# A change to a kernel

A Trainium2 kernel in raw Bass. Each change is traced through the code before it is run; then its result is given, and at the end why.

## The inputs

From the reference program:

~~~python
kernel_name = 'mk_gnn_resnorm_d4_gnn_r8_54fa87'
~~~

The reference program's inputs, by name, type and shape:

~~~text
x: float32 [12500, 96]
src: int32 [200000]
dst: int32 [200000]
edge_attr_32: float32 [200000, 32]
edge_weight: float32 [200000]
L0_gnn_mW1: float32 [128, 96]
L0_gnn_mb1: float32 [96]
L0_gnn_mW2: float32 [96, 96]
L0_gnn_mb2: float32 [96]
L0_gnn_gW1: float32 [128, 96]
L0_gnn_gb1: float32 [96]
L0_gnn_gW2: float32 [96, 1]
L0_gnn_gb2: float32 [1]
L0_gnn_uW1: float32 [192, 96]
L0_gnn_ub1: float32 [96]
L0_gnn_uW2: float32 [96, 96]
L0_gnn_ub2: float32 [96]
L0_gnn_ln_g: float32 [96]
L0_gnn_ln_b: float32 [96]
L2_gnn_W1: float32 [96, 96]
L2_gnn_b1: float32 [96]
L2_gnn_W2: float32 [96, 96]
L2_gnn_b2: float32 [96]
L2_gnn_bn_gamma: float32 [96]
L2_gnn_bn_beta: float32 [96]
L2_gnn_bn_mean: float32 [96]
L2_gnn_bn_var: float32 [96]
L3_gnn_mlp_w: float32 [96, 192]
L3_gnn_mlp_b: float32 [96]
~~~

## The kernel

This version passes the check below. Parts that the changes do not touch are left out, as marked.

~~~python
import concourse.bass as bass
from concourse import mybir
from contextlib import ExitStack
N = 12500
F = 96
EF = 32
E = 200000
P = 128
EPS = 1e-5
NB = 100
NREAL = -(-N // P)
NPAD = NB * P
BINS = NREAL + 1
BINS_DVE = BINS - NB // 2
COPIES = 8
TPM = 1568
EPAD = P * TPM
TILES = 1664
assert (E + 127 * NREAL) // P <= TILES and TILES % P == 0 and EPAD - E >= P and TPM % 8 == 0
TCH = TILES // P
TCOL = TILES + 8
HALF = 4
HALVES = TILES // HALF
PAIRS = HALVES // 2
STAGES = HALVES + 2
MW = 98
CH = 4
CHUNKS = NB // CH
def build(nc, a, out):
    f32, i32, bf16 = mybir.dt.float32, mybir.dt.int32, mybir.dt.bfloat16
    ALU = mybir.AluOpType
    ACT = mybir.ActivationFunctionType
    AX = mybir.AxisListType
    DVE = mybir.EngineType.DVE
    SPE = mybir.EngineType.SP
    ds = bass.ds
    ctx = ExitStack()
    with ctx:
        def sb(name, shape, dt=f32):
            return ctx.enter_context(nc.sbuf_tensor(name, shape, dt))
        def sem(name):
            return ctx.enter_context(nc.semaphore(name))
        table0 = nc.dram_tensor("table0", (NPAD, 2 * F), f32).ap()
        table = {i: nc.dram_tensor(f"table{i}", (NPAD, F), f32).ap() for i in (2, 3, 4)}
        copy = [nc.dram_tensor(f"copy{i}", (NPAD + P, F), f32).ap() for i in range(COPIES)]
        tile_dram = nc.dram_tensor("tile_dram", (2 * TCH, P), i32).ap()
        X = sb("X", [P, NB, F])
        AGG = sb("AGG", [P, NB, MW])
        BIG = sb("BIG", [P, NB * F])
        MD = sb("MD", [P, 3, TCOL])
        tile_row = sb("tile_row", [1, 2 * TILES], i32)
        G = sb("G", [P, 8, 2 * F])
        Z = sb("Z", [P, 8, 2 * F])
        H = sb("H", [P, 8, 2 * F + 1])
        M = sb("M", [P, 8, MW])
        S = sb("S", [P, 8, P])
        CT = sb("CT", [P, 8, P])
        EA = CT[0:EF, :, :]
# ... lines 59 to 69 left out
        ident = sb("ident", [P, P])
# ... lines 71 to 79 left out
        first = sb("first", [P, 8])
# ... lines 81 to 88 left out
        W0 = sb("W0", [F + 1, 2 * F])
        WE = sb("WE", [EF, 2 * F])
# ... lines 91 to 107 left out
        Gf = G[:, :, :].rearrange("p a b -> p (a b)")
        Zf = Z[:, :, :].rearrange("p a b -> p (a b)")
        Hf = H[:, :, :].rearrange("p a b -> p (a b)")
        AS = Gf[:, 0:CH * 97].rearrange("p (k f) -> p k f", k=CH)
        XS = Gf[:, 512:512 + CH * F].rearrange("p (k f) -> p k f", k=CH)
        AT = Zf[0:F + 1, 0:CH * P]
        XT = Zf[0:F + 1, 512:1024]
        GT = Zf[0:F, 1024:1536]
        UT = Hf[0:F + 1, 0:512]
        YT = Hf[0:F, 512:1024]
        DIAG = Zf[:, 0:8 * P].rearrange("p (t e) -> p t e", e=P)
        SAME = Hf[:, 0:8 * P].rearrange("p (t e) -> p t e", e=P)
        MSG = Gf[:, 0:8 * F].rearrange("p (t f) -> p t f", f=F)
# ... lines 121 to 125 left out
        ROWS = BIG[:, 0:3 * TCH * P].rearrange("p (k c e) -> p k c e", k=3, e=P)
        ROWI = BIG[:, 3 * TCH * P:5 * TCH * P].bitcast(i32).rearrange("p (k c e) -> p k c e", k=2, e=P)
        AC = AGG[:, :, :].rearrange("p b f -> p (b f)")[:, 0:NB * F].rearrange("p (b f) -> p b f", f=F)
        TX = BIG[:, :].rearrange("p (b f) -> p b f", f=F)
        Af = AGG[:, :, 0:F]
        T0X = [Zf[0:F + 1, 0:256], Zf[0:F + 1, 256:512]]
        T0S = [Gf[:, 0:384], Gf[:, 384:768]]
        LOADS = 29
        PS = [ctx.enter_context(nc.psum_tensor(f"bank{i}", [P, 512], f32)) for i in range(8)]
        seg_bank = [PS[0], PS[1]]
        z_bank = [[PS[2], PS[3]], [PS[4], PS[5]]]
        s_load = sem("s_load")
        s_pm = sem("s_pm")
        const_ready = sem("const_ready")
        dve_step = sem("dve_step")
# ... lines 141 to 148 left out
        rows_f = sem("rows_f")
        rows_t = sem("rows_t")
        md_ready = sem("md_ready")
        s_xt = [sem("s_xt0"), sem("s_xt1")]
        t0_mm = sem("t0_mm")
        t0_ev = sem("t0_ev")
        s_t0 = [sem("s_t00"), sem("s_t01")]
        idx_staged = sem("idx_staged")
        s_g = [[sem(f"s_g{p}_{h}") for h in range(2)] for p in range(5)]
        s_ea = [sem("s_ea0"), sem("s_ea1")]
# ... lines 159 to 169 left out
        pass_done = sem("pass_done")
        a_staged = sem("a_staged")
        x_staged = sem("x_staged")
        p_at = sem("p_at")
        p_xt = sem("p_xt")
        a_ev = sem("a_ev")
        x_ev = sem("x_ev")
        p_gt = sem("p_gt")
        g_ev = sem("g_ev")
        p_u = sem("p_u")
        u_ev = sem("u_ev")
        p_up = sem("p_up")
# ... lines 182 to 186 left out
        bc_done = sem("bc_done")
        same_ready = sem("same_ready")
        ct_done = sem("ct_done")
        ct_ev = sem("ct_ev")
        msg_done = sem("msg_done")
# ... lines 192 to 202 left out
        ones_row = sem("ones_row")
        hi_ready = sem("hi_ready")
        sgn_done = sem("sgn_done")
        hist_step = sem("hist_step")
# ... lines 207 to 210 left out
        def chain(eng, semaphore):
            count = [0]
            def step(ins):
                count[0] += 1
                ins.then_inc(semaphore, 1)
                eng.wait_ge(semaphore, count[0])
            return step
        def table_view(ap):
            return ap.rearrange("(p b) f -> p b f", p=P)
        def meta(k, t0, n):
            return MD[:, k, ds(t0, n)]
        def skewed(eng, total, parts):
            lags = max(lag for _, lag in parts)
            def round_(c):
                for part, lag in parts:
                    if not isinstance(c, int) or 0 <= c - lag < total:
                        part(c - lag)
            for c in range(lags):
                round_(c)
            with eng.Fori(lags, total) as c:
                round_(c)
            for c in range(total, total + lags):
                round_(c)
        def turn(p):
            return p if p == 0 else p - 1
        WEIGHTED = (False, True, False, False, True)
        @block.sync
        def _(sp):
            sp.dma_start(pm_dst, a["dst"].rearrange("(p t) -> p t", p=P)).then_inc(s_pm, 16)
            loads = [
                (X[:, :, :], a["x"]),
                (W0[0:F, 0:F], a["gW1"][0:F, :]), (W0[0:F, F:2 * F], a["mW1"][0:F, :]),
                (W0[F:F + 1, 0:F], a["gb1"].unsqueeze(0)), (W0[F:F + 1, F:2 * F], a["mb1"].unsqueeze(0)),
                (WE[:, 0:F], a["gW1"][F:F + EF, :]), (WE[:, F:2 * F], a["mW1"][F:F + EF, :]),
                (gw2[:, :], a["gW2"].rearrange("f a -> (a f)").partition_broadcast(P)),
                (gb2[:, :], a["gb2"].partition_broadcast(P)),
                (W2a[0:F, :], a["mW2"]), (W2a[F:F + 1, :], a["mb2"].unsqueeze(0)),
                (U1x[:, :], a["uW1"][0:F, :]), (U1g[:, :], a["uW1"][F:2 * F, :]),
                (U2[0:F, :], a["uW2"]), (U2[F:F + 1, :], a["ub2"].unsqueeze(0)),
                (lng[:, :], a["ln_g"].partition_broadcast(P)), (lnb[:, :], a["ln_b"].partition_broadcast(P)),
                (C1[:, :], a["W1"]), (C2[:, :], a["W2"]), (b2r[:, :], a["b2"].partition_broadcast(P)),
                (L3x[0:F, :], a["mlp_wT"][0:F, :]), (L3x[F:F + 1, :], a["mlp_b"].unsqueeze(0)),
                (L3g[:, :], a["mlp_wT"][F:2 * F, :]),
            ] + [(vec[:, i:i + 1], a[n].unsqueeze(1)) for i, n in enumerate(("ub1", "b1", "bn_gamma", "bn_beta", "bn_mean", "bn_var"))]
            for o, i in loads:
                sp.dma_start(o, i).then_inc(s_load, 16)
            assert len(loads) == LOADS
            with sp.Fori(0, NB // 4) as i:
                for h in range(2):
                    sp.wait_ge(t0_mm, i * 2 + h + 1)
                    sp.nop(nofuse=True)
                    sp.dma_start(T0X[h][0:F, :], a["xT"][:, ds(i * 512 + h * 256, 256)]).then_inc(s_xt[h], 16)
            sp.wait_ge(trow_out, 1)
            sp.dma_start(tile_dram, tp_i[:, :]).then_inc(s_trow, 16)
            sp.wait_ge(s_trow, 16)
            sp.dma_start(tile_row[0:1, :], tile_dram.rearrange("(o c) p -> o (c p)", o=1)).then_inc(s_trow, 16)
            sp.wait_ge(s_trow, 32)
            with sp.Fori(0, PAIRS) as i:
                _, first = nc.values_load_multi_w_load_instructions(
                    tile_row[0:1, ds(i * 8 + TILES, 8)], engines=[SPE], min_val=0, max_val=EPAD - P,
                    skip_runtime_bounds_check_because="DVE clamps the first edge to EPAD - 128")
                for h in range(2):
                    sp.wait_ge(z_mm, i * 2 + h + 1)
                    sp.nop(nofuse=True)
                    for u in range(HALF):
                        sp.dma_start(EA[:, HALF * h + u, :], a["eaT"][:, ds(first[HALF * h + u], P)]).then_inc(s_ea[h], 16)
            for k in range(COPIES):
                sp.wait_ge(s_sc[k], 16 * PAIRS)
            for k in range(COPIES):
                if k >= 2:
                    sp.wait_ge(copy_added, k - 1)
                sp.dma_start((AC, TX)[k % 2], table_view(copy[k][0:NPAD, :])).then_inc(s_back[k % 2], 16)
            for p, on_chip in ((2, TX), (3, TX), (4, X[:, :, :])):
                sp.wait_ge(x_ready, p)
                sp.dma_start(table_view(table[p]), on_chip).then_inc(s_table, 16)
            sp.wait_ge(x_ready, 5)
            sp.dma_start(out, X[:, :, :]).then_inc(s_out, 16)
            sp.wait_ge(s_out, 16)
        @block.gpsimd
        def _(pool):
# ... lines 291 to 309 left out
            def gathers(p, src_table, width):
                with pool.Fori(0, PAIRS) as i:
                    for h in range(2):
                        pool.wait_ge(idx_staged, i * 2 + (STAGES * turn(p) + h + 1))
                        if p == 0:
                            pool.wait_ge(z_added, i * 2 + h + 1)
                        else:
                            pool.wait_ge(seg_done, i * 2 + (HALVES * turn(p) + h + 1))
                        pool.nop(nofuse=True)
                        for u in range(HALF * h, HALF * h + HALF):
                            pool.indirect_dma_start(
                                out=G[:, u, 0:width], out_offset=None, in_=src_table,
                                in_offset=bass.IndirectOffsetOnAxis(ap=idx_st[:, u:u + 1], axis=0)).then_inc(s_g[p][h], 16)
            def stage_agg(first, width):
                def part(k):
                    pool.wait_ge(p_at, k + first + 1)
                    pool.tensor_copy(AS[:, :, 0:width], AGG[:, ds(k * CH, CH), 0:width]).then_inc(a_staged, 1)
                return part
            def stage_x(first):
                def part(k):
                    pool.wait_ge(p_xt, k + first + 1)
                    pool.tensor_copy(XS[:, :, :], X[:, ds(k * CH, CH), :]).then_inc(x_staged, 1)
                return part
            for h in range(2):
                pool.wait_ge(s_t0[h], 16 * (NB // 4))
            pool.wait_ge(t0_mm, NB // 2 + 2)
            gathers(0, table0, 2 * F)
            pool.wait_ge(pass_done, 1)
            skewed(pool, CHUNKS, [(stage_x(0), 1), (stage_agg(0, F + 1), 0)])
            pool.wait_ge(s_zero, 16 * 2 * COPIES)
            with pool.Fori(0, PAIRS) as i:
                for h in range(2):
# ... lines 342 to 348 left out
            for p in (2, 3, 4):
# ... lines 350 to 352 left out
                gathers(p, table[p], F)
                pool.wait_ge(pass_done, p)
                if p == 2:
                    skewed(pool, CHUNKS, [(stage_agg(CHUNKS, F), 0)])
                if p == 4:
                    skewed(pool, CHUNKS, [(stage_agg(2 * CHUNKS, F), 0), (stage_x(CHUNKS), 0)])
        @block.tensor
        def _(pe):
            mm = nc.tensor.matmul
            for s in (t0_mm, bc_done, ct_done, msg_done):
                pe.sem_inc(s, 2)
            pe.sem_inc(seg_done, 2)
            pe.sem_inc(z_mm, 2)
            for s in (p_at, p_xt, p_gt, p_u, p_up):
                pe.sem_inc(s, 1)
            pe.wait_ge(s_load, 16 * LOADS)
            pe.wait_ge(ones_row, 1)
            with pe.Fori(0, NB // 4) as i:
                for h in range(2):
                    pe.wait_ge(s_xt[h], i * 16 + 16)
                    pe.wait_ge(t0_ev, i * 2 + h + 1)
                    for k in range(2):
                        last = mm(z_bank[0][h][:, k * 192:(k + 1) * 192], T0X[h][:, k * P:(k + 1) * P], W0[:, :], start=True, stop=True)
                    last.then_inc(t0_mm, 1)
            pe.wait_ge(cnt_ready, 1)
            pe.wait_ge(sgn_done, BINS - BINS_DVE)
            mm(PS[6][:, 0:BINS], ones[:, :], cnt[:, :], start=True, stop=True).then_inc(tot_ready, 1)
            pe.wait_ge(tiles_known, 1)
            nc.tensor.transpose(PS[7][0:2 * TCH, 0:P], tcol[:, 0:2, :].rearrange("p a c -> p (a c)"), ident[:, :]).then_inc(tcol_t, 1)
            for c in range(TCH):
                pe.wait_ge(rows_f, 1)
# ... lines 384 to 388 left out
            def z_half(i, h):
                pe.wait_ge(s_ea[h], i * 64 + 64)
                pe.wait_ge(z_added, i * 2 + h + 1)
                for u in range(HALF):
                    last = mm(z_bank[h][u // 2][:, (u % 2) * 192:(u % 2) * 192 + 192], EA[:, HALF * h + u, :], WE[:, :], start=True, stop=True)
                last.then_inc(z_mm, 1)
            def seg_half(p, i, h, width):
                if p == 0:
                    pe.wait_ge(m_ready, i * 2 + h + 1)
                else:
                    pe.wait_ge(s_g[p][h], i * 64 + 64)
                pe.wait_ge(s_ready, i * 2 + (HALVES * turn(p) + h + 1))
                pe.wait_ge(agg_added, i * 8 + (TILES * turn(p) + 4 * h + 4))
                for u in range(HALF):
                    rhs = M[:, HALF * h + u, :] if p == 0 else G[:, HALF * h + u, 0:F]
                    last = mm(seg_bank[h][:, u * P:u * P + width], S[:, HALF * h + u, :], rhs, start=True, stop=True)
                last.then_inc(seg_done, 1)
            pe.wait_ge(md_ready, TCH)
            pe.wait_ge(t0_ev, NB // 2 + 2)
            z_half(0, 0)
            z_half(0, 1)
            with pe.Fori(0, PAIRS - 1) as i:
# ... lines 411 to 415 left out
            seg_half(0, PAIRS - 1, 1, MW)
            def transpose_agg(first, width):
                def part(k):
                    pe.wait_ge(a_staged, k + first + 1)
                    pe.wait_ge(a_ev, k + first + 1)
                    for j in range(CH):
                        last = nc.tensor.transpose(PS[2][0:width, j * P:(j + 1) * P], AS[:, j, 0:width], ident[:, :])
                    last.then_inc(p_at, 1)
                return part
            def transpose_x(first):
                def part(k):
                    pe.wait_ge(x_staged, k + first + 1)
                    pe.wait_ge(x_ev, k + first + 1)
                    for j in range(CH):
                        last = nc.tensor.transpose(PS[3][0:F, j * P:(j + 1) * P], XS[:, j, :], ident[:, :])
                    last.then_inc(p_xt, 1)
                return part
            def aggregated(k):
                pe.wait_ge(a_ev, k + 2)
                pe.wait_ge(g_ev, k + 1)
                mm(PS[4][0:F, :], W2a[:, :], AT, start=True, stop=True).then_inc(p_gt, 1)
            def update_hidden(k):
                pe.wait_ge(g_ev, k + 2)
                pe.wait_ge(x_ev, k + 2)
                pe.wait_ge(u_ev, k + 1)
                mm(PS[5][0:F, :], U1x[:, :], XT[0:F, :], start=True, stop=False)
                mm(PS[5][0:F, :], U1g[:, :], GT, start=False, stop=True).then_inc(p_u, 1)
            def update(k):
                pe.wait_ge(u_ev, k + 2)
                pe.wait_ge(h_done, k + 1)
                for j in range(CH):
                    last = mm(PS[6][:, j * F:(j + 1) * F], UT[:, j * P:(j + 1) * P], U2[:, :], start=True, stop=True)
                last.then_inc(p_up, 1)
            pe.wait_ge(ones_row, 2)
            skewed(pe, CHUNKS, [(update, 3), (update_hidden, 2), (aggregated, 1), (transpose_x(0), 1), (transpose_agg(0, F + 1), 0)])
            def spread(i, h):
                pe.wait_ge(diag_ready, i * 2 + h + 1)
                pe.wait_ge(same_ready, i * 2 + h + 1)
                for u in range(HALF * h, HALF * h + HALF):
                    last = mm(PS[h][:, (u % HALF) * P:(u % HALF + 1) * P], ones[:, :], DIAG[:, u, :], start=True, stop=True)
                last.then_inc(bc_done, 1)
            def messages(i, h, b):
                pe.wait_ge(same_ready, i * 2 + h + 3)
                pe.wait_ge(ct_ev, i * 2 + h + 1)
                for u in range(HALF * h, HALF * h + HALF):
                    last = mm(PS[2 + h][:, (u % HALF) * P:(u % HALF + 1) * P], S[:, u, :], SAME[:, u, :], start=True, stop=True)
                last.then_inc(ct_done, 1)
                pe.wait_ge(ct_ev, i * 2 + h + 3)
                pe.wait_ge(msg_ev, i * 2 + h + 1)
                for u in range(HALF * h, HALF * h + HALF):
                    last = mm(PS[4 + h][:, (u % HALF) * F:(u % HALF + 1) * F], CT[:, u, :],
                              X[:, ds(b[u], 1), :].rearrange("p b f -> p (b f)"), start=True, stop=True)
                last.then_inc(msg_done, 1)
            def tile_blocks(i):
                _, b = nc.values_load_multi_w_load_instructions(
                    tile_row[0:1, ds(i * 8, 8)], engines=[mybir.EngineType.PE], min_val=0, max_val=NREAL,
                    skip_runtime_bounds_check_because="the block of a tile is clamped to NREAL when it is computed")
                return b
# ... lines 474 to 485 left out
            def agg_pass(p):
                with pe.Fori(0, PAIRS) as i:
                    for h in range(2):
                        seg_half(p, i, h, F)
            agg_pass(2)
            def conv1(k):
                pe.wait_ge(a_ev, k + CHUNKS + 2)
                pe.wait_ge(z2_ev, k + 1)
                mm(PS[4][0:F, :], C1[:, :], AT[0:F, :], start=True, stop=True).then_inc(p_gt, 1)
            def conv2(k):
                pe.wait_ge(bn_ready, k + 2)
                pe.wait_ge(h_done, k + CHUNKS + 1)
                for j in range(CH):
                    last = mm(PS[6][:, j * F:(j + 1) * F], YT[:, j * P:(j + 1) * P], C2[:, :], start=True, stop=True)
                last.then_inc(p_up, 1)
            skewed(pe, CHUNKS, [(conv2, 2), (conv1, 1), (transpose_agg(CHUNKS, F), 0)])
            agg_pass(3)
            agg_pass(4)
            def output(k):
                pe.wait_ge(a_ev, k + 2 * CHUNKS + 2)
                pe.wait_ge(x_ev, k + CHUNKS + 2)
                pe.wait_ge(h_done, k + 2 * CHUNKS + 1)
                for j in range(CH):
                    mm(PS[6][:, j * F:(j + 1) * F], XT[:, j * P:(j + 1) * P], L3x[:, :], start=True, stop=False)
                    last = mm(PS[6][:, j * F:(j + 1) * F], AT[0:F, j * P:(j + 1) * P], L3g[:, :], start=False, stop=True)
                last.then_inc(p_up, 1)
            pe.wait_ge(ones_row, 3)
            skewed(pe, CHUNKS, [(output, 1), (transpose_agg(2 * CHUNKS, F), 0), (transpose_x(CHUNKS), 0)])
        @block.scalar
        def _(act):
            step = chain(act, act_step)
            act_fn = nc.scalar.activation
            act.sem_inc(t0_ev, 2)
            act.sem_inc(a_ev, 1)
            act.sem_inc(ct_ev, 2)
            act.sem_inc(msg_ev, 2)
            act.sem_inc(u_ev, 1)
            act.sem_inc(z2_ev, 1)
            def t0_half(i, h, again):
                act.wait_ge(t0_mm, i * 2 + h + 3)
                if again:
                    act.wait_ge(s_t0[h], i * 16)
                act_fn(T0S[h], z_bank[0][h][:, 0:384], ACT.Copy).then_inc(t0_ev, 1)
                act.wait_ge(t0_ev, i * 2 + h + 3)
                act.dma_start(table_view(table0)[:, ds(i * 4 + h * 2, 2), :].rearrange("p b f -> p (b f)"), T0S[h]).then_inc(s_t0[h], 16)
            act.wait_ge(hi_ready, 1)
            with act.Fori(0, BINS - BINS_DVE) as b:
                act_fn(hjunk_act, hi_f, ACT.Sign, bias=minus_bin[:, ds(b + BINS_DVE, 1)],
                       accum_out=cnt[:, ds(b + BINS_DVE, 1)]).then_inc(sgn_done, 1)
                act.wait_ge(sgn_done, b + 1)
            for h in range(2):
                t0_half(0, h, False)
            with act.Fori(1, NB // 4) as i:
                for h in range(2):
                    t0_half(i, h, True)
            act.wait_ge(const_ready, 12)
            step(act_fn(hgb2[:, :], gb2[:, :], ACT.Copy, scale=0.5))
            def stage(p, i, h):
                act.wait_ge(idx_staged, i * 2 + (STAGES * turn(p) + h)) if not (p == 0 and isinstance(i, int) and i == 0) else None
                act_fn(idx_st[:, HALF * h:HALF * h + HALF], meta(0, i * 8 + HALF * h, HALF), ACT.Copy).then_inc(idx_staged, 1)
            def gelu(i, h):
                act.wait_ge(z_added, i * 2 + h + 3)
                if not isinstance(i, int):
                    act.wait_ge(lin_ready, i * 2 + h - 1)
                    act.wait_ge(m_ready, i * 2 + h - 1)
                act_fn(H[:, HALF * h:HALF * h + HALF, 0:2 * F], Z[:, HALF * h:HALF * h + HALF, :], ACT.Gelu).then_inc(h_ready, 1)
            def gated(i, h):
                sl = slice(HALF * h, HALF * h + HALF)
                act.wait_ge(lin_ready, i * 2 + h + 1)
                act_fn(gth[:, sl], glin[:, sl], ACT.Tanh, bias=hgb2[:, :], scale=0.5).then_inc(th_ready, 1)
                act.wait_ge(th_ready, i * 2 + h + 1)
                act_fn(gate[:, sl], gth[:, sl], ACT.Identity, bias=half[:, :], scale=0.5).then_inc(gate_ready, 1)
                act.wait_ge(gate_ready, i * 2 + h + 1)
                act.wait_ge(seg_done, i * 2 + h + 1)
                for u in range(HALF * h, HALF * h + HALF):
                    last = act_fn(M[:, u, 0:F + 1], H[:, u, F:2 * F + 1], ACT.Copy, scale=gate[:, u:u + 1])
                last.then_inc(m_ready, 1)
# ... lines 563 to 583 left out
            def agg_copy(first, rows, freed, freed_first):
                def part(k):
                    act.wait_ge(p_at, k + first + 2)
                    act.wait_ge(freed, k + freed_first + 1)
                    act_fn(AT[0:rows, :], PS[2][0:rows, :], ACT.Copy).then_inc(a_ev, 1)
                return part
            def update_gelu(k):
                act.wait_ge(p_u, k + 2)
                act.wait_ge(p_up, k + 1)
                act_fn(UT[0:F, :], PS[5][0:F, :], ACT.Gelu, bias=vec[:, 0:1]).then_inc(u_ev, 1)
            skewed(act, CHUNKS, [(update_gelu, 2), (agg_copy(0, F + 1, p_gt, 0), 0)])
            sqrts = [0]
            def sqrt(o, i, scale, bias):
                sqrts[0] += 1
                act.wait_ge(var_ready, sqrts[0])
                act_fn(o, i, ACT.Sqrt, bias=bias, scale=scale).then_inc(act_sqrt, 1)
            def ln_sqrt():
                sqrt(stat[:, 2, :], stat[:, 1, :], 1.0 / F, eps[:, :])
            ln_sqrt()
            ln_sqrt()
            def ct_copy(i, h):
                act.wait_ge(ct_done, i * 2 + h + 3)
                act.wait_ge(msg_done, i * 2 + h + 1)
                act_fn(CT[:, HALF * h:HALF * h + HALF, :], PS[2 + h][:, :].rearrange("p (t e) -> p t e", e=P), ACT.Copy).then_inc(ct_ev, 1)
            def msg_copy(i, h, again):
                act.wait_ge(msg_done, i * 2 + h + 3)
                if again:
                    for u in range(HALF * h, HALF * h + HALF):
                        act.wait_ge(s_sc[u], i * 16)
                act_fn(MSG[:, HALF * h:HALF * h + HALF, :], PS[4 + h][:, 0:HALF * F].rearrange("p (t f) -> p t f", f=F), ACT.Copy).then_inc(msg_ev, 1)
# ... lines 614 to 621 left out
            def stagings(p):
                act.wait_ge(x_ready, p)
                for h in range(2):
                    act.wait_ge(idx_staged, STAGES * turn(p) + h)
                    act_fn(idx_st[:, HALF * h:HALF * h + HALF], meta(0, HALF * h, HALF), ACT.Copy).then_inc(idx_staged, 1)
                with act.Fori(0, PAIRS) as i:
                    for h in range(2):
                        act.wait_ge(s_g[p][h], i * 64 + 64)
                        stage(p, i + 1, h)
# ... lines 631 to 634 left out
            def conv1_bias(k):
                act.wait_ge(p_gt, k + CHUNKS + 2)
                act.wait_ge(lk_done, k + 1)
                act_fn(GT, PS[4][0:F, :], ACT.Identity, bias=vec[:, 1:2]).then_inc(z2_ev, 1)
            skewed(act, CHUNKS, [(conv1_bias, 1), (agg_copy(CHUNKS, F, p_gt, CHUNKS), 0)])
            stagings(3)
# ... lines 641 to 645 left out
        def _(dve):
# ... lines 647 to 650 left out
            dve.sem_inc(agg_added, 8)
            for s in (x_ev, g_ev, h_done, lk_done, bn_ready):
                dve.sem_inc(s, 1)
            v.memset(Zf[F:F + 1, 0:512], 1.0).then_inc(ones_row, 1)
            dve.wait_ge(const_ready, 12)
            step(v.tensor_copy(iota_row[:, :], iota_i[:, :]))
            step(v.tensor_copy(tile_id[:, :], tile_id_i[:, :]))
# ... lines 658 to 662 left out
            step(v.tensor_single_scalar(hi_i, pm_dst, 7, ALU.logical_shift_right))
            step(v.tensor_copy(hi_f, hi_i))
            dve.engine_nop().then_inc(hi_ready, 1)
            with dve.Fori(0, BINS_DVE) as b:
                v.tensor_scalar(hjunk, hi_f, iota_row[:, ds(b, 1)], None, ALU.is_equal, ALU.add,
                                accum_out=cnt[:, ds(b, 1)]).then_inc(hist_step, 1)
                dve.wait_ge(hist_step, b + 1)
            dve.engine_nop().then_inc(cnt_ready, 1)
            c, nt, ti, dg, one = (row_f[:, k, :] for k in range(5))
            step(v.memset(one, 1.0))
# ... lines 673 to 709 left out
            def blocks(col):
                _, b = nc.values_load_multi_w_load_instructions(
                    tile_row[0:1, ds(col, 8)], engines=[DVE], min_val=0, max_val=NREAL,
                    skip_runtime_bounds_check_because="the block of a tile is clamped to NREAL when it is computed")
                return b
            def one_hot(p, i, h, u):
                slot = HALF * h + u
                lo = meta(1, i * 8 + slot, 1)
                if WEIGHTED[p]:
                    ins = v.tensor_scalar(S[:, slot, :], iota_row[:, :], lo, meta(2, i * 8 + slot, 1), ALU.is_equal, ALU.mult)
                else:
                    ins = v.tensor_scalar(S[:, slot, :], iota_row[:, :], lo, None, ALU.is_equal)
                if u == HALF - 1:
                    ins.then_inc(s_ready, 1)
            def add(p, i, h, u, b, width):
                dve.wait_ge(agg_added, i * 8 + (TILES * turn(p) + HALF * h + u + 8))
                v.tensor_tensor(AGG[:, ds(b[HALF * h + u], 1), 0:width].rearrange("p b f -> p (b f)"),
                                AGG[:, ds(b[HALF * h + u], 1), 0:width].rearrange("p b f -> p (b f)"),
                                seg_bank[h][:, u * P:u * P + width], ALU.add).then_inc(agg_added, 1)
            def hots_and_adds(p, hot, add_, b, width):
                if hot:
                    dve.wait_ge(seg_done, hot[0] * 2 + (HALVES * turn(p) + hot[1] + 1))
                if add_:
                    dve.wait_ge(seg_done, add_[0] * 2 + (HALVES * turn(p) + add_[1] + 3))
                for u in range(HALF):
                    if add_:
                        add(p, add_[0], add_[1], u, b, width)
                    if hot:
                        one_hot(p, hot[0], hot[1], u)
            def z_add(i, h):
                dve.wait_ge(s_g[0][h], i * 64 + 64)
                dve.wait_ge(z_mm, i * 2 + h + 3)
                if not isinstance(i, int):
                    dve.wait_ge(h_ready, i * 2 + h - 1)
                for k in range(2):
                    sl = slice(HALF * h + 2 * k, HALF * h + 2 * k + 2)
                    last = v.tensor_tensor(Z[:, sl, :], G[:, sl, :], z_bank[h][k][:, 0:384].rearrange("p (t f) -> p t f", t=2), ALU.add)
                last.then_inc(z_added, 1)
            def gate_lin(i, h):
                dve.wait_ge(h_ready, i * 2 + h + 1)
                sl = slice(HALF * h, HALF * h + HALF)
                if not (isinstance(i, int) and i == 0 and h == 0):
                    dve.wait_ge(lin_ready, i * 2 + h)
                v.tensor_tensor(prod[:, :, :], H[:, sl, 0:F], gw2[:, :].unsqueeze(1).to_broadcast([P, HALF, F]), ALU.mult).then_inc(prod_ready, 1)
                dve.wait_ge(prod_ready, i * 2 + h + 1)
                v.reduce_sum(glin[:, sl], prod[:, :, :], axis=AX.X).then_inc(lin_ready, 1)
# ... lines 756 to 767 left out
            L = PAIRS - 1
# ... lines 769 to 773 left out
            dve.wait_ge(m_ready, HALVES)
            v.memset(Hf[F:F + 1, 0:512], 1.0).then_inc(ones_row, 1)
            step(v.tensor_scalar(deg[:, :], AGG[:, :, MW - 1:MW].rearrange("p b f -> p (b f)"), 1.0, None, ALU.add))
            dve.engine_nop().then_inc(pass_done, 1)
            def x_copy(first, freed, freed_first):
                def part(k):
                    dve.wait_ge(p_xt, k + first + 2)
                    dve.wait_ge(freed, k + freed_first + 1)
                    v.tensor_copy(XT[0:F, :], PS[3][0:F, :]).then_inc(x_ev, 1)
                return part
            def aggregated_copy(k):
                dve.wait_ge(p_gt, k + 2)
                dve.wait_ge(p_u, k + 1)
                v.tensor_copy(GT, PS[4][0:F, :]).then_inc(g_ev, 1)
            def add_update(k):
                dve.wait_ge(p_up, k + 2)
                v.tensor_tensor(AGG[:, ds(k * CH, CH), 0:F], X[:, ds(k * CH, CH), :],
                                PS[6][:, 0:CH * F].rearrange("p (k f) -> p k f", k=CH), ALU.add).then_inc(h_done, 1)
            skewed(dve, CHUNKS, [(add_update, 3), (aggregated_copy, 1), (x_copy(0, p_u, 0), 1)])
            dve.wait_ge(h_done, CHUNKS + 1)
            sqrts = [0]
            def root():
                sqrts[0] += 1
                dve.engine_nop().then_inc(var_ready, 1)
                dve.wait_ge(act_sqrt, sqrts[0])
            def wide(x):
                return x.unsqueeze(2).to_broadcast([P, NB, F])
            def per_feature(x):
                return x.unsqueeze(1).to_broadcast([P, NB, F])
            def layernorm(Y, square, result=None):
                mean, var, std = stat[:, 0, :], stat[:, 1, :], stat[:, 2, :]
                step(v.reduce_sum(mean, Y, axis=AX.X))
                step(v.tensor_scalar(mean, mean, 1.0 / F, None, ALU.mult))
                step(v.tensor_tensor(Y, Y, wide(mean), ALU.subtract))
                step(v.tensor_tensor(square, Y, Y, ALU.mult))
                step(v.reduce_sum(var, square, axis=AX.X))
                root()
                step(v.reciprocal(std, std))
                step(v.tensor_tensor(Y if result is None else result, Y, wide(std), ALU.mult))
# ... lines 813 to 819 left out
            def hots_and_diags(i, h, again):
                if again:
                    dve.wait_ge(ct_done, i * 2 + h + 1)
                    dve.wait_ge(bc_done, i * 2 + h + 1)
                for u in range(HALF):
                    slot = HALF * h + u
                    last = v.tensor_scalar(DIAG[:, slot, :], ident[:, :], meta(0, i * 8 + slot, 1), None, ALU.mult)
                last.then_inc(diag_ready, 1)
                for u in range(HALF):
                    slot = HALF * h + u
                    last = v.tensor_scalar(S[:, slot, :], iota_row[:, :], meta(1, i * 8 + slot, 1), meta(2, i * 8 + slot, 1),
                                           ALU.is_equal, ALU.mult)
            def same_and_places(i, h, again):
                J = i * 2 + h
# ... lines 834 to 870 left out
            def tile_pass(p):
                dve.wait_ge(agg_zero, p - 1)
                hots_and_adds(p, (0, 0), None, None, F)
                with dve.Fori(0, PAIRS - 1) as i:
                    b = blocks(i * 8)
                    hots_and_adds(p, (i, 1), (i, 0), b, F)
                    hots_and_adds(p, (i + 1, 0), (i, 1), b, F)
                b = blocks((PAIRS - 1) * 8)
                hots_and_adds(p, (PAIRS - 1, 1), (PAIRS - 1, 0), b, F)
                hots_and_adds(p, None, (PAIRS - 1, 1), b, F)
                dve.wait_ge(agg_added, TILES * (turn(p) + 1) + 8)
# ... lines 882 to 895 left out
            def leaky_norm(k):
                dve.wait_ge(z2_ev, k + 2)
                dve.wait_ge(bn_ready, k + 1)
                v.scalar_tensor_tensor(XT[0:F, :], GT, 0.05, GT, ALU.mult, ALU.max).then_inc(lk_done, 1)
                dve.wait_ge(lk_done, k + 2)
                dve.wait_ge(p_up, k + CHUNKS + 1)
                v.tensor_scalar(YT, XT[0:F, :], vec[:, 6:7], vec[:, 7:8], ALU.mult, ALU.add).then_inc(bn_ready, 1)
            def conv2_scaled(k):
                dve.wait_ge(p_up, k + CHUNKS + 2)
                v.tensor_tensor(TX[:, ds(k * CH, CH), :], PS[6][:, 0:CH * F].rearrange("p (k f) -> p k f", k=CH),
                                dinv[:, ds(k * CH, CH)].unsqueeze(2).to_broadcast([P, CH, F]), ALU.mult).then_inc(h_done, 1)
            skewed(dve, CHUNKS, [(conv2_scaled, 2), (leaky_norm, 1)])
            dve.wait_ge(h_done, 2 * CHUNKS + 1)
            dve.engine_nop().then_inc(x_ready, 1)
            tile_pass(3)
            step(v.tensor_tensor(Af, Af, TX, ALU.add))
            step(v.tensor_tensor(Af, Af, wide(dinv[:, :]), ALU.mult))
            step(v.tensor_tensor(Af, Af, per_feature(b2r[:, :]), ALU.add))
            dve.engine_nop().then_inc(pass_done, 1)
            step(v.tensor_tensor(Xa, Xa, Af, ALU.add))
            layernorm(Xa, TX)
            dve.engine_nop().then_inc(x_ready, 1)
            tile_pass(4)
            v.memset(Zf[F:F + 1, 512:1024], 1.0).then_inc(ones_row, 1)
            dve.engine_nop().then_inc(pass_done, 1)
            def output_add(k):
                dve.wait_ge(p_up, k + 2 * CHUNKS + 2)
                v.tensor_tensor(AGG[:, ds(k * CH, CH), 0:F], X[:, ds(k * CH, CH), :],
                                PS[6][:, 0:CH * F].rearrange("p (k f) -> p k f", k=CH), ALU.add).then_inc(h_done, 1)
            skewed(dve, CHUNKS, [(output_add, 1), (x_copy(CHUNKS, p_up, 2 * CHUNKS), 0)])
            dve.wait_ge(h_done, 3 * CHUNKS + 1)
            layernorm(Af, TX, Xa)
            dve.engine_nop().then_inc(x_ready, 1)
NAMES = {
# ... lines 930 to 936 left out
def kernel(**inputs):
# ... lines 938 to 940 left out
    def padded(v, fill):
        v = np.asarray(v)
        return np.concatenate([v, np.full((EPAD - E,), fill, v.dtype)])
    x = np.zeros((NPAD, F), np.asarray(inputs["x"]).dtype)
    x[:N] = inputs["x"]
    xT = x.T
# ... lines 947 to 958 left out
    for name, v in host.items():
        v = np.ascontiguousarray(v)
        arrays[f"in_{name}"] = v
        aps[name] = nc.dram_tensor(f"in_{name}", v.shape, mybir.dt.from_np(v.dtype), kind="ExternalInput").ap()
    out = nc.dram_tensor("out", (P, NB, F), mybir.dt.float32, kind="ExternalOutput").ap()
# ... lines 964 to 967 left out
~~~

## The check

Each version is built for the chip and then run in the instruction-level simulator with its race detector on. The run must end, and the outputs must be finite and agree with the reference within bounds. A version can fail by a data race, a semaphore race, a deadlock, NaN or inf, wrong values, a read of memory that it has not written, or a refusal by the build. The simulator fills memory that was never written with NaN and refuses most reads of bytes that still belong to an earlier tile.

## Change 1, to the kernel above

~~~diff
--- before.py
+++ after.py
@@ -11,7 +11,10 @@
 NREAL = -(-N // P)
 NPAD = NB * P
 BINS = NREAL + 1
-BINS_DVE = BINS - NB // 2
+T0_SLOTS = 5
+T0_ROUNDS = NB // (2 * T0_SLOTS)
+BINS_DVE = BINS - (T0_SLOTS + 1) * T0_ROUNDS
+BINS_ROUND = 3
 COPIES = 8
 TPM = 1568
 EPAD = P * TPM
@@ -128,12 +131,13 @@
         AC = AGG[:, :, :].rearrange("p b f -> p (b f)")[:, 0:NB * F].rearrange("p (b f) -> p b f", f=F)
         TX = BIG[:, :].rearrange("p (b f) -> p b f", f=F)
         Af = AGG[:, :, 0:F]
-        T0X = [Zf[0:F + 1, 0:256], Zf[0:F + 1, 256:512]]
-        T0S = [Gf[:, 0:384], Gf[:, 384:768]]
-        LOADS = 29
+        T0X = [Zf[0:F + 1, j * 2 * P:(j + 1) * 2 * P] for j in range(T0_SLOTS)]
+        T0S = [Gf[:, j * 4 * F:(j + 1) * 4 * F] for j in range(T0_SLOTS - 1)] + [BIG[:, 5 * TPM:5 * TPM + 4 * F]]
+        LOADS = 28
         PS = [ctx.enter_context(nc.psum_tensor(f"bank{i}", [P, 512], f32)) for i in range(8)]
         seg_bank = [PS[0], PS[1]]
         z_bank = [[PS[2], PS[3]], [PS[4], PS[5]]]
+        t0_bank = PS[1:1 + T0_SLOTS]
         s_load = sem("s_load")
         s_pm = sem("s_pm")
         const_ready = sem("const_ready")
@@ -149,10 +153,12 @@
         rows_f = sem("rows_f")
         rows_t = sem("rows_t")
         md_ready = sem("md_ready")
-        s_xt = [sem("s_xt0"), sem("s_xt1")]
+        s_x = sem("s_x")
+        s_xt = [sem(f"s_xt{j}") for j in range(T0_SLOTS)]
         t0_mm = sem("t0_mm")
         t0_ev = sem("t0_ev")
-        s_t0 = [sem("s_t00"), sem("s_t01")]
+        s_t0 = [sem(f"s_t0{j}") for j in range(T0_SLOTS)]
+        s_xc = sem("s_xc")
         idx_staged = sem("idx_staged")
         s_g = [[sem(f"s_g{p}_{h}") for h in range(2)] for p in range(5)]
         s_ea = [sem("s_ea0"), sem("s_ea1")]
@@ -238,7 +244,6 @@
         def _(sp):
             sp.dma_start(pm_dst, a["dst"].rearrange("(p t) -> p t", p=P)).then_inc(s_pm, 16)
             loads = [
-                (X[:, :, :], a["x"]),
                 (W0[0:F, 0:F], a["gW1"][0:F, :]), (W0[0:F, F:2 * F], a["mW1"][0:F, :]),
                 (W0[F:F + 1, 0:F], a["gb1"].unsqueeze(0)), (W0[F:F + 1, F:2 * F], a["mb1"].unsqueeze(0)),
                 (WE[:, 0:F], a["gW1"][F:F + EF, :]), (WE[:, F:2 * F], a["mW1"][F:F + EF, :]),
@@ -255,11 +260,12 @@
             for o, i in loads:
                 sp.dma_start(o, i).then_inc(s_load, 16)
             assert len(loads) == LOADS
-            with sp.Fori(0, NB // 4) as i:
-                for h in range(2):
-                    sp.wait_ge(t0_mm, i * 2 + h + 1)
+            with sp.Fori(0, T0_ROUNDS) as i:
+                for j in range(T0_SLOTS):
+                    sp.wait_ge(t0_mm, i * T0_SLOTS + j + 1)
                     sp.nop(nofuse=True)
-                    sp.dma_start(T0X[h][0:F, :], a["xT"][:, ds(i * 512 + h * 256, 256)]).then_inc(s_xt[h], 16)
+                    sp.dma_start(T0X[j][0:F, :], a["xT"][:, ds(i * (T0_SLOTS * 2 * P) + j * 2 * P, 2 * P)]).then_inc(s_xt[j], 16)
+            sp.dma_start(X[:, :, :], a["x"]).then_inc(s_x, 16)
             sp.wait_ge(trow_out, 1)
             sp.dma_start(tile_dram, tp_i[:, :]).then_inc(s_trow, 16)
             sp.wait_ge(s_trow, 16)
@@ -274,6 +280,11 @@
                     sp.nop(nofuse=True)
                     for u in range(HALF):
                         sp.dma_start(EA[:, HALF * h + u, :], a["eaT"][:, ds(first[HALF * h + u], P)]).then_inc(s_ea[h], 16)
+            sp.wait_ge(pass_done, 1)
+            with sp.Fori(0, CHUNKS) as k:
+                sp.wait_ge(p_u, k + 1)
+                sp.nop(nofuse=True)
+                sp.dma_start(XT[0:F, :], a["xT"][:, ds(k * (CH * P), CH * P)]).then_inc(s_xc, 16)
             for k in range(COPIES):
                 sp.wait_ge(s_sc[k], 16 * PAIRS)
             for k in range(COPIES):
@@ -325,17 +336,15 @@
                     pool.wait_ge(p_at, k + first + 1)
                     pool.tensor_copy(AS[:, :, 0:width], AGG[:, ds(k * CH, CH), 0:width]).then_inc(a_staged, 1)
                 return part
-            def stage_x(first):
-                def part(k):
-                    pool.wait_ge(p_xt, k + first + 1)
-                    pool.tensor_copy(XS[:, :, :], X[:, ds(k * CH, CH), :]).then_inc(x_staged, 1)
-                return part
-            for h in range(2):
-                pool.wait_ge(s_t0[h], 16 * (NB // 4))
-            pool.wait_ge(t0_mm, NB // 2 + 2)
+            def stage_x(k):
+                pool.wait_ge(p_xt, k + 1)
+                pool.tensor_copy(XS[:, :, :], X[:, ds(k * CH, CH), :]).then_inc(x_staged, 1)
+            for j in range(T0_SLOTS):
+                pool.wait_ge(s_t0[j], 16 * T0_ROUNDS)
+            pool.wait_ge(t0_mm, NB // 2 + T0_SLOTS)
             gathers(0, table0, 2 * F)
             pool.wait_ge(pass_done, 1)
-            skewed(pool, CHUNKS, [(stage_x(0), 1), (stage_agg(0, F + 1), 0)])
+            skewed(pool, CHUNKS, [(stage_agg(0, F + 1), 0)])
             pool.wait_ge(s_zero, 16 * 2 * COPIES)
             with pool.Fori(0, PAIRS) as i:
                 for h in range(2):
@@ -355,11 +364,12 @@
                 if p == 2:
                     skewed(pool, CHUNKS, [(stage_agg(CHUNKS, F), 0)])
                 if p == 4:
-                    skewed(pool, CHUNKS, [(stage_agg(2 * CHUNKS, F), 0), (stage_x(CHUNKS), 0)])
+                    skewed(pool, CHUNKS, [(stage_agg(2 * CHUNKS, F), 0), (stage_x, 0)])
         @block.tensor
         def _(pe):
             mm = nc.tensor.matmul
-            for s in (t0_mm, bc_done, ct_done, msg_done):
+            pe.sem_inc(t0_mm, T0_SLOTS)
+            for s in (bc_done, ct_done, msg_done):
                 pe.sem_inc(s, 2)
             pe.sem_inc(seg_done, 2)
             pe.sem_inc(z_mm, 2)
@@ -367,15 +377,15 @@
                 pe.sem_inc(s, 1)
             pe.wait_ge(s_load, 16 * LOADS)
             pe.wait_ge(ones_row, 1)
-            with pe.Fori(0, NB // 4) as i:
-                for h in range(2):
-                    pe.wait_ge(s_xt[h], i * 16 + 16)
-                    pe.wait_ge(t0_ev, i * 2 + h + 1)
+            with pe.Fori(0, T0_ROUNDS) as i:
+                for j in range(T0_SLOTS):
+                    pe.wait_ge(s_xt[j], i * 16 + 16)
+                    pe.wait_ge(t0_ev, i * T0_SLOTS + j + 1)
                     for k in range(2):
-                        last = mm(z_bank[0][h][:, k * 192:(k + 1) * 192], T0X[h][:, k * P:(k + 1) * P], W0[:, :], start=True, stop=True)
+                        last = mm(t0_bank[j][:, k * 192:(k + 1) * 192], T0X[j][:, k * P:(k + 1) * P], W0[:, :], start=True, stop=True)
                     last.then_inc(t0_mm, 1)
             pe.wait_ge(cnt_ready, 1)
-            pe.wait_ge(sgn_done, BINS - BINS_DVE)
+            pe.wait_ge(sgn_done, BINS - BINS_DVE + 1)
             mm(PS[6][:, 0:BINS], ones[:, :], cnt[:, :], start=True, stop=True).then_inc(tot_ready, 1)
             pe.wait_ge(tiles_known, 1)
             nc.tensor.transpose(PS[7][0:2 * TCH, 0:P], tcol[:, 0:2, :].rearrange("p a c -> p (a c)"), ident[:, :]).then_inc(tcol_t, 1)
@@ -404,7 +414,7 @@
                     last = mm(seg_bank[h][:, u * P:u * P + width], S[:, HALF * h + u, :], rhs, start=True, stop=True)
                 last.then_inc(seg_done, 1)
             pe.wait_ge(md_ready, TCH)
-            pe.wait_ge(t0_ev, NB // 2 + 2)
+            pe.wait_ge(t0_ev, NB // 2 + T0_SLOTS)
             z_half(0, 0)
             z_half(0, 1)
             with pe.Fori(0, PAIRS - 1) as i:
@@ -422,21 +432,19 @@
                         last = nc.tensor.transpose(PS[2][0:width, j * P:(j + 1) * P], AS[:, j, 0:width], ident[:, :])
                     last.then_inc(p_at, 1)
                 return part
-            def transpose_x(first):
-                def part(k):
-                    pe.wait_ge(x_staged, k + first + 1)
-                    pe.wait_ge(x_ev, k + first + 1)
-                    for j in range(CH):
-                        last = nc.tensor.transpose(PS[3][0:F, j * P:(j + 1) * P], XS[:, j, :], ident[:, :])
-                    last.then_inc(p_xt, 1)
-                return part
+            def transpose_x(k):
+                pe.wait_ge(x_staged, k + 1)
+                pe.wait_ge(x_ev, k + 1)
+                for j in range(CH):
+                    last = nc.tensor.transpose(PS[3][0:F, j * P:(j + 1) * P], XS[:, j, :], ident[:, :])
+                last.then_inc(p_xt, 1)
             def aggregated(k):
                 pe.wait_ge(a_ev, k + 2)
                 pe.wait_ge(g_ev, k + 1)
                 mm(PS[4][0:F, :], W2a[:, :], AT, start=True, stop=True).then_inc(p_gt, 1)
             def update_hidden(k):
                 pe.wait_ge(g_ev, k + 2)
-                pe.wait_ge(x_ev, k + 2)
+                pe.wait_ge(s_xc, k * 16 + 16)
                 pe.wait_ge(u_ev, k + 1)
                 mm(PS[5][0:F, :], U1x[:, :], XT[0:F, :], start=True, stop=False)
                 mm(PS[5][0:F, :], U1g[:, :], GT, start=False, stop=True).then_inc(p_u, 1)
@@ -447,7 +455,7 @@
                     last = mm(PS[6][:, j * F:(j + 1) * F], UT[:, j * P:(j + 1) * P], U2[:, :], start=True, stop=True)
                 last.then_inc(p_up, 1)
             pe.wait_ge(ones_row, 2)
-            skewed(pe, CHUNKS, [(update, 3), (update_hidden, 2), (aggregated, 1), (transpose_x(0), 1), (transpose_agg(0, F + 1), 0)])
+            skewed(pe, CHUNKS, [(update, 3), (update_hidden, 2), (aggregated, 1), (transpose_agg(0, F + 1), 0)])
             def spread(i, h):
                 pe.wait_ge(diag_ready, i * 2 + h + 1)
                 pe.wait_ge(same_ready, i * 2 + h + 1)
@@ -503,41 +511,36 @@
             agg_pass(4)
             def output(k):
                 pe.wait_ge(a_ev, k + 2 * CHUNKS + 2)
-                pe.wait_ge(x_ev, k + CHUNKS + 2)
+                pe.wait_ge(x_ev, k + 2)
                 pe.wait_ge(h_done, k + 2 * CHUNKS + 1)
                 for j in range(CH):
                     mm(PS[6][:, j * F:(j + 1) * F], XT[:, j * P:(j + 1) * P], L3x[:, :], start=True, stop=False)
                     last = mm(PS[6][:, j * F:(j + 1) * F], AT[0:F, j * P:(j + 1) * P], L3g[:, :], start=False, stop=True)
                 last.then_inc(p_up, 1)
             pe.wait_ge(ones_row, 3)
-            skewed(pe, CHUNKS, [(output, 1), (transpose_agg(2 * CHUNKS, F), 0), (transpose_x(CHUNKS), 0)])
+            skewed(pe, CHUNKS, [(output, 1), (transpose_agg(2 * CHUNKS, F), 0), (transpose_x, 0)])
         @block.scalar
         def _(act):
             step = chain(act, act_step)
             act_fn = nc.scalar.activation
-            act.sem_inc(t0_ev, 2)
+            act.sem_inc(sgn_done, 1)
             act.sem_inc(a_ev, 1)
             act.sem_inc(ct_ev, 2)
             act.sem_inc(msg_ev, 2)
             act.sem_inc(u_ev, 1)
             act.sem_inc(z2_ev, 1)
-            def t0_half(i, h, again):
-                act.wait_ge(t0_mm, i * 2 + h + 3)
-                if again:
-                    act.wait_ge(s_t0[h], i * 16)
-                act_fn(T0S[h], z_bank[0][h][:, 0:384], ACT.Copy).then_inc(t0_ev, 1)
-                act.wait_ge(t0_ev, i * 2 + h + 3)
-                act.dma_start(table_view(table0)[:, ds(i * 4 + h * 2, 2), :].rearrange("p b f -> p (b f)"), T0S[h]).then_inc(s_t0[h], 16)
-            act.wait_ge(hi_ready, 1)
-            with act.Fori(0, BINS - BINS_DVE) as b:
+            def count_below(b):
                 act_fn(hjunk_act, hi_f, ACT.Sign, bias=minus_bin[:, ds(b + BINS_DVE, 1)],
                        accum_out=cnt[:, ds(b + BINS_DVE, 1)]).then_inc(sgn_done, 1)
-                act.wait_ge(sgn_done, b + 1)
-            for h in range(2):
-                t0_half(0, h, False)
-            with act.Fori(1, NB // 4) as i:
-                for h in range(2):
-                    t0_half(i, h, True)
+            act.wait_ge(hi_ready, 1)
+            with act.Fori(0, T0_ROUNDS) as i:
+                for j in range(T0_SLOTS):
+                    act.wait_ge(t0_ev, i * T0_SLOTS + j + T0_SLOTS + 1)
+                    act.dma_start(table_view(table0)[:, ds(i * 2 * T0_SLOTS + 2 * j, 2), :].rearrange("p b f -> p (b f)"), T0S[j]).then_inc(s_t0[j], 16)
+                    act.wait_ge(sgn_done, i * (T0_SLOTS + 1) + j + 1)
+                    count_below(i * (T0_SLOTS + 1) + j)
+                act.wait_ge(sgn_done, i * (T0_SLOTS + 1) + T0_SLOTS + 1)
+                count_below(i * (T0_SLOTS + 1) + T0_SLOTS)
             act.wait_ge(const_ready, 12)
             step(act_fn(hgb2[:, :], gb2[:, :], ACT.Copy, scale=0.5))
             def stage(p, i, h):
@@ -651,7 +654,9 @@
             dve.sem_inc(agg_added, 8)
             for s in (x_ev, g_ev, h_done, lk_done, bn_ready):
                 dve.sem_inc(s, 1)
-            v.memset(Zf[F:F + 1, 0:512], 1.0).then_inc(ones_row, 1)
+            dve.sem_inc(t0_ev, T0_SLOTS)
+            dve.sem_inc(hist_step, 1)
+            v.memset(Zf[F:F + 1, 0:T0_SLOTS * 2 * P], 1.0).then_inc(ones_row, 1)
             dve.wait_ge(const_ready, 12)
             step(v.tensor_copy(iota_row[:, :], iota_i[:, :]))
             step(v.tensor_copy(tile_id[:, :], tile_id_i[:, :]))
@@ -663,10 +668,25 @@
             step(v.tensor_single_scalar(hi_i, pm_dst, 7, ALU.logical_shift_right))
             step(v.tensor_copy(hi_f, hi_i))
             dve.engine_nop().then_inc(hi_ready, 1)
-            with dve.Fori(0, BINS_DVE) as b:
+            def count_bin(b):
+                dve.wait_ge(hist_step, b + 1)
                 v.tensor_scalar(hjunk, hi_f, iota_row[:, ds(b, 1)], None, ALU.is_equal, ALU.add,
                                 accum_out=cnt[:, ds(b, 1)]).then_inc(hist_step, 1)
-                dve.wait_ge(hist_step, b + 1)
+            def t0_copy(i, j, again):
+                dve.wait_ge(t0_mm, i * T0_SLOTS + j + T0_SLOTS + 1)
+                if again:
+                    dve.wait_ge(s_t0[j], i * 16)
+                v.tensor_copy(T0S[j], t0_bank[j][:, 0:4 * F]).then_inc(t0_ev, 1)
+            for j in range(T0_SLOTS):
+                t0_copy(0, j, False)
+            with dve.Fori(1, T0_ROUNDS) as i:
+                for b in range(BINS_ROUND):
+                    count_bin(i * BINS_ROUND + (b - BINS_ROUND))
+                for j in range(T0_SLOTS):
+                    t0_copy(i, j, True)
+            with dve.Fori(BINS_ROUND * (T0_ROUNDS - 1), BINS_DVE) as b:
+                count_bin(b)
+            dve.wait_ge(hist_step, BINS_DVE + 1)
             dve.engine_nop().then_inc(cnt_ready, 1)
             c, nt, ti, dg, one = (row_f[:, k, :] for k in range(5))
             step(v.memset(one, 1.0))
@@ -775,12 +795,6 @@
             v.memset(Hf[F:F + 1, 0:512], 1.0).then_inc(ones_row, 1)
             step(v.tensor_scalar(deg[:, :], AGG[:, :, MW - 1:MW].rearrange("p b f -> p (b f)"), 1.0, None, ALU.add))
             dve.engine_nop().then_inc(pass_done, 1)
-            def x_copy(first, freed, freed_first):
-                def part(k):
-                    dve.wait_ge(p_xt, k + first + 2)
-                    dve.wait_ge(freed, k + freed_first + 1)
-                    v.tensor_copy(XT[0:F, :], PS[3][0:F, :]).then_inc(x_ev, 1)
-                return part
             def aggregated_copy(k):
                 dve.wait_ge(p_gt, k + 2)
                 dve.wait_ge(p_u, k + 1)
@@ -789,7 +803,8 @@
                 dve.wait_ge(p_up, k + 2)
                 v.tensor_tensor(AGG[:, ds(k * CH, CH), 0:F], X[:, ds(k * CH, CH), :],
                                 PS[6][:, 0:CH * F].rearrange("p (k f) -> p k f", k=CH), ALU.add).then_inc(h_done, 1)
-            skewed(dve, CHUNKS, [(add_update, 3), (aggregated_copy, 1), (x_copy(0, p_u, 0), 1)])
+            dve.wait_ge(s_x, 16)
+            skewed(dve, CHUNKS, [(add_update, 3), (aggregated_copy, 1)])
             dve.wait_ge(h_done, CHUNKS + 1)
             sqrts = [0]
             def root():
@@ -922,7 +937,11 @@
                 dve.wait_ge(p_up, k + 2 * CHUNKS + 2)
                 v.tensor_tensor(AGG[:, ds(k * CH, CH), 0:F], X[:, ds(k * CH, CH), :],
                                 PS[6][:, 0:CH * F].rearrange("p (k f) -> p k f", k=CH), ALU.add).then_inc(h_done, 1)
-            skewed(dve, CHUNKS, [(output_add, 1), (x_copy(CHUNKS, p_up, 2 * CHUNKS), 0)])
+            def x_copy(k):
+                dve.wait_ge(p_xt, k + 2)
+                dve.wait_ge(p_up, k + 2 * CHUNKS + 1)
+                v.tensor_copy(XT[0:F, :], PS[3][0:F, :]).then_inc(x_ev, 1)
+            skewed(dve, CHUNKS, [(output_add, 1), (x_copy, 0)])
             dve.wait_ge(h_done, 3 * CHUNKS + 1)
             layernorm(Af, TX, Xa)
             dve.engine_nop().then_inc(x_ready, 1)
~~~

### Trace

1. Hunks in order.
   - Constants: `T0_SLOTS = 5`, `T0_ROUNDS = 10`, `BINS_DVE`, `BINS_ROUND = 3`.
   - Buffers: five `T0X` in Zf; four `T0S` in Gf and one in BIG; `LOADS` 28; `t0_bank = PS[1:6]`.
   - Semaphores: `s_x`, five `s_xt`, five `s_t0`, `s_xc`.
   - Sync: X leaves `loads`; five-slot T0X loop; X load on `s_x`; new loop loading XT from xT.
   - Pool: `stage_x` only in pass 4; waits on five `s_t0`.
   - PE: five-slot table loop; `sgn_done` threshold plus one; `transpose_x` only for the output; `update_hidden` waits `s_xc`.
   - ACT: table DMAs interleaved with sign counts; no PSUM copies there.
   - DVE: `t0_ev` and `hist_step` seeds, wider ones row, `t0_copy` interleaved with `count_bin`, `x_copy` moved, wait on `s_x`.

2. Do the bins still cover everything? NREAL is 98 and BINS 99, so BINS_DVE = 99 - 60 = 39. ACT computes 6i + j for j = 0..4 and 6i + 5: trip 0 gives 0..5, trip 4 gives 24..29, trip 9 gives 54..59, landing in columns 39..98. DVE takes 0..2 at i = 1, 12..14 at i = 5, 24..26 at i = 9, then `Fori(27, 39)`. All 99 columns are written once. The conversion of sign sums is in left-out lines that can follow BINS_DVE by name.

3. Do the count waits hang? `sgn_done` starts at 1; count n waits n + 1 and PE waits 61 = 1 + 60. `hist_step` starts at 1, bin b waits b + 1, and the end waits 40. Each is met by its predecessor, and the wait also orders the junk output against its last writer. Closed by `act.wait_ge(sgn_done, i * (T0_SLOTS + 1) + j + 1)`.

4. Table ring. `t0_mm` and `t0_ev` start at 5. Sync at (0,0) waits 1, so five loads go out; at (1,0) it waits 6, the first matmul group. PE at (1,0) waits `t0_ev` 6, the first copy. DVE at (0,0) waits `t0_mm` 6; at (5,2) it waits 33 and `s_t0[2]` 80, five completed stores; at (9,4) 55 and 144. ACT at (9,4) waits `t0_ev` 55. Each slot has its own DMA semaphore and one DMA in flight, so 16 per trip is unambiguous. DVE needs ACT only for earlier stores, and ACT needs DVE only for copies already reachable, so no cycle appears. `hi_ready` precedes the copies on DVE.

5. Shapes. T0X ends at column 5 × 256 = 1280 of Zf's 1536; the memset covers 0..1279 of row 96, disjoint from the DMA rows 0..95. T0S ends at 1536 in Gf. Each bank holds 384 of 512 fp32, and each matmul writes 192 columns within one bank. DVE reads PSUM and writes SBUF, a legal route. Table blocks are 10i + 2j, up to 98..99; xT columns reach 12800. These close.

6. PSUM handover: PS[1] and PS[4], PS[5] are new for the table. PE passes `cnt_ready` only after DVE has gone through every `t0_copy`, and later `t0_ev >= 55`. The left-out row transposes lie after `cnt_ready`. No conflict follows.

7. The fifth staging slot: `BIG[:, 5 * TPM:5 * TPM + 4 * F]` is columns 7840..8223. Who else owns those? `ROWS` is 0..4991. `ROWI = BIG[:, 3 * TCH * P:5 * TCH * P]`, with TCH = 13, is 4992..8319. The slot lies wholly in ROWI's second plane, which starts at 6656: chunks 9 to 12.

8. What orders the writers of ROWI behind the last store from that slot? At (9,4) ACT issues the table0 DMA from `T0S[4]`, raising `s_t0[4]` from 144 to 160. DVE's last wait on it is 144. ACT then runs two more sign counts and never waits for 160. `sgn_done` 61 therefore proves the store was issued, not that it finished reading BIG. The Trainium skill's DMA page gives the completion semaphore's full increment as what shows a DMA finished; an engine's progress after issuing is no substitute.

9. The only printed wait for 160 is `pool.wait_ge(s_t0[j], 16 * T0_ROUNDS)`, directly before `gathers(0, ...)`. ROWI feeds the metadata preparation: MD must be complete (`md_ready`) before tiles are processed, and ACT stages gather indices from MD. Can ROWI's writes come after the pool wait? Between that wait and `gathers(0, ...)` only the `t0_mm` wait is printed, with no ROWI write. The producers are therefore in the pool lines ahead of the wait, or on DVE or ACT. The exact lines are left out, but they are unchanged, and the old program kept table staging in Gf only, so nothing printed gives them a reason to wait for `s_t0`. `trow_out`, `tot_ready` and `tiles_known` carry bin results, not store completion. A write to ROWI can overlap the outstanding read of the fifth slot. Time between them may be long, but that is not an ordering.

10. Does slots 0..3 share this fault? They are in Gf; the pool waits all five semaphores before gathers overwrite G. Those close. Earlier trips of slot 4 close by `dve.wait_ge(s_t0[j], i * 16)`; only the final store remains open.

11. XT load. It waits `pass_done` 1, after DVE has waited `m_ready` for all halves, so Z reads by gelu are finished. Then `p_u` k + 1: seed 1 for k = 0, 13 for k = 12, 25 for k = 24, each meaning the previous `update_hidden` has read XT. PE waits `s_xc` 16, 208, 400. XT columns 512..1023 are disjoint from AT and GT. xT columns k × 512 match the four 128-node blocks by the same mapping as the table loop. Closed.

12. X moves to `s_x`. DVE waits 16 before `add_update`, the first printed X read. Later PE message reads depend on DVE's residual result, and pool's pass-4 reads follow `pass_done` 4. `LOADS` falls by exactly the removed X entry, 28. The output path: x_ev seed 1, `x_copy(0)` waits p_xt 2, and `output(0)` waits x_ev 2; at k = 24, 26 and 26. `p_up` 2 × 25 + k + 1 frees XT. No leftover counts from the first update remain, since those parts were removed on pool, PE and DVE together.

13. Weighing: the table ring, counts, XT reload and X load close. The open fault is the final store out of BIG columns 7840..8223 against ROWI's preparation, with no completion wait printed between them. The left-out ROWI writers leave some doubt. The forecast is a data race; values may well survive on the actual schedule.

Verdict before the run: it fails with a data race (chance of passing: 24 in 100).

### Result

The version failed with a data race.

~~~text
RaceCondition: Single-core race (core 0)
WRITE(BIG) without proper synchronization with prior op READ(BIG) that updates s_t04 to 160, but this WRITE only waited on s_t04 >= 144. The prior op is SDMA packets on HWDGE queue of Activation (qActDynamicHW) engines 0,1,2,3,4,5,6,7,8,9,10,11,12,13,14,15 (#49 on engine 0).
Prior Instruction I-1591 : ACT DMACopy out=[dt.float32@table0_set:R[Activation_tmp_1589][[19200, 128], [1, 384]], R64[Activation_bcreg1_lo:Activation_bcreg1_hi]] in=[dt.float32@BIG_set+7840:[[9600, 128], [1, 384]], R64[Activation_bcreg1_lo:Activation_bcreg1_hi]] queue=qActDynamicHW mode=Copy oob_is_err=True cce_op=AluOpType.bypass single_packet=False ant_dge_precooked=True  update:S[s_t04]+=16
Current Instruction I-2205 : DVE TensorScalarPtr wait:S[dve_step]>=38 out=[dt.int32@BIG_set+6656:[[9600, 128], [1, 1664]]] in=[dt.int32@BIG_set:[[9600, 128], [1, 1664]], 7] op0=AluOpType.logical_shift_right reverse0=False op1=AluOpType.bypass reverse1=False apply_transpose=False is_tensor_scalar_addr=False is_scalar_tensor_tensor=False is_tensor_tensor_scan=False negate_second_output=False  update:S[dve_step]++1
~~~

## Trying a fix

Steps 7 to 9 found this. I-1591 is the tenth store from `T0S[4]`, reading BIG from 7840. I-2205 is DVE's shift into BIG 6656..8319, and DVE had waited only for 144 on `s_t04`. DVE needs a wait for 160 before it prepares metadata; slots 0..3 lie in G.

~~~diff
--- before.py
+++ after.py
@@ -688,4 +688,5 @@
                 count_bin(b)
             dve.wait_ge(hist_step, BINS_DVE + 1)
+            dve.wait_ge(s_t0[T0_SLOTS - 1], 16 * T0_ROUNDS)
             dve.engine_nop().then_inc(cnt_ready, 1)
             c, nt, ti, dg, one = (row_f[:, k, :] for k in range(5))
~~~

Ten stores raise `s_t0[4]` to 160, and the new wait precedes `cnt_ready` and the metadata writes on DVE. ACT's last store needs `t0_ev` 55 and sign counts, all reachable without `cnt_ready`, so no cycle arises. No buffer or increment is added. The remaining risk is a second fault that the first one hid, in the XT reload or in a left-out line that uses the old counts; the printed waits for both close. Chance of passing: 84 in 100.

The patched version passed the check.

The run confirms that waiting for `s_t0[4]` to reach 160 on DVE orders the store before the reuse of BIG, and that no deadlock follows; the patched version was not run on a chip. The patch cures the fault. It gives up the overlap of the last store with `cnt_ready` and the work behind it. A slot in BIG from column 8320 on would also clear `ROWI`; views of BIG in left-out lines would have to be compared too. "the printed waits for both close" goes too far: printed waits cannot vouch for a left-out line.

## Why change 1 failed

An engine's write to bytes that a DMA reads has to be ordered behind that DMA's completion, which its full completion increment shows. The rule comes from the message and from the DMA page of the Trainium skill. Before the change, both staging slots lay in `Gf`, and the pool waited for all their stores ahead of the gathers that overwrite it. The order would be missing on a chip too; whether the store would still be reading by then was not measured.

The trace in hindsight. Steps 7 and 8 decide it, and both hold: the slot inside `ROWI`'s second plane, and the missing tenth completion.

Step 9 rested on left-out lines for the writer of `ROWI`, placing it on the pool, DVE or ACT; the message settles that it is DVE. Steps 6 and 12 leaned partly on unseen lines as well; the patched version, which keeps those parts, shows no fault there under the check.

To carry over. When a ring's staging slot is placed in a buffer that a later phase reuses, compare its columns with every view of that buffer, and check that the next writer is ordered behind the completion of the slot's last DMA, by its own wait or through another engine's, since the in-loop wait here stops one store short.
